# A change to a kernel

A Trainium2 kernel in raw Bass. Each change is traced through the code before it is run; then its result is given, and at the end why.

## The inputs

From the reference program:

~~~python
kernel_name = 'mk_conv_preact_d2_conv_nchw128_fa776f'
_drawn_inputs = setup_inputs
def setup_inputs(seed: int = 0):
    np.random.seed(seed)
    _w = jnp.asarray
    def _rec_inputs():
        import jax
        import jax.numpy as jnp
        _gk = jax.random.key(seed)
        x = -0.0003929 + 0.9999 * jax.random.normal(jax.random.fold_in(_gk, 1), (8, 128, 128, 128), jnp.float32)
        return x
    x = _rec_inputs()
    def _L0_conv_setup():
        import jax, jax.numpy as jnp
        import numpy as np
        HEADS = 4
        DIM_HEAD = 32
        DIM = 128
        HIDDEN = HEADS * DIM_HEAD
        key = jax.random.key(seed)
        k1, k2, k3, k4 = jax.random.split(key, 4)
        B, C, H, W = (8, DIM, 128, 128)
        x = jax.random.normal(k1, (B, C, H, W), dtype=jnp.float32)
        w_qkv = jax.random.normal(k2, (3 * HIDDEN, DIM), dtype=jnp.float32) * (1.0 / np.sqrt(DIM))
        w_out = jax.random.normal(k3, (DIM, HIDDEN), dtype=jnp.float32) * (1.0 / np.sqrt(HIDDEN))
        b_out = jax.random.normal(k4, (DIM,), dtype=jnp.float32) * 0.01
        return {'x': x, 'w_qkv': w_qkv, 'w_out': w_out, 'b_out': b_out}
    _L0_conv_all = _L0_conv_setup()
    _L0_conv_in = {k: v for k, v in _L0_conv_all.items() if k in ('w_qkv', 'w_out', 'b_out', )}
    del _L0_conv_all
    def _L1_conv_setup():
        import jax, jax.numpy as jnp
        import numpy as np
        K = 3
        OUT = 128
        PAD = K // 2
        key = jax.random.key(seed)
        k1, k2 = jax.random.split(key)
        x = jax.random.normal(k1, (32, 128, 56, 56), dtype=jnp.float32)
        weight = jax.random.normal(k2, (K * K * OUT, 128), dtype=jnp.float32) * 0.05
        return {'x': x, 'weight': weight}
    _L1_conv_all = _L1_conv_setup()
    _L1_conv_in = {k: v for k, v in _L1_conv_all.items() if k in ('weight', )}
    del _L1_conv_all
    return {
        "x": x,
        "L0_conv_w_qkv": _L0_conv_in["w_qkv"],
        "L0_conv_w_out": _L0_conv_in["w_out"],
        "L0_conv_b_out": _L0_conv_in["b_out"],
        "L1_conv_weight": _L1_conv_in["weight"],
    }
def setup_inputs(seed=0):
    import zlib
    import numpy as np
    out = dict(_drawn_inputs(seed))
    spreads = {}
    factors = {'L0_conv_b_out': 6.295}
    for name, (base, spread) in spreads.items():
        noise = np.random.default_rng([zlib.crc32(name.encode()), seed]).standard_normal(out[name].shape)
        drawn = base * np.exp(spread * noise) if base else spread * noise
        out[name] = jnp.asarray(drawn.astype(out[name].dtype))
    for name, factor in factors.items():
        out[name] = (out[name] * factor).astype(out[name].dtype)
    return out
~~~

## The kernel

This version passes the check below. Parts that the changes do not touch are left out, as marked.

~~~python
from contextlib import ExitStack
import numpy as np
import concourse.bass as bass
import concourse.mybir as mybir
IMAGES, CH, HEIGHT, WIDTH = 8, 128, 128, 128
PIXELS = HEIGHT * WIDTH
GROUPS = 32
HEADS = 4
KSIZE = 3
EPS = 1e-5
CHUNK = 512
TILES = PIXELS // CHUNK
SUB = CHUNK // 128
LOADS = 8
PER_LOAD = TILES // LOADS
CT = 2 * CHUNK
CTILES = PIXELS // CT
MACROS = CTILES // 2
PAIRS = CT // (2 * WIDTH)
UNITS = 4
M1, M2, M0, M3 = range(UNITS)
PADDED = WIDTH + 2
COLUMNS = (0, 2, 1)
ONES = 1
GRAM = ONES + CH
HUGE = 3.0e38
W_PIECES = [(M1, 0, 1), (M1, 1, 2), (M1, 2, 3), (M2, 0, 2), (M2, 2, 3), (M0, 0, 3), (M3, 0, 3)]
NEXT_UNIT_AT = 3
CHAIN = 4
ATTEND = range(2, 5)
PER_SLOT = 3
FIRST_PROJECTION = 20
PROJECTED = (3, 3, 3, 3, 3, 3, 3, 3, 3, 3, 2)
EARLY = (0, 3, 3, 2, 3, 3, 3, 3, 3, 3)
STATISTICS = (0, 2, 2, 2, 0)
# ... lines 36 to 45 left out
    slot = 4 * macro + tile - FIRST_PROJECTION
# ... lines 47 to 55 left out
def early_statistics(macro, tile):
    slot = 4 * macro + tile - FIRST_PROJECTION
    return range(sum(EARLY[:slot]), sum(EARLY[:slot + 1])) if 0 <= slot < len(EARLY) else ()
def build(nc, x, w_key, w_value, w_query, w_out, b_out, w_top, w_middle, w_bottom, identity, group_mean, head_mask, out):
    f32, f32r = mybir.dt.float32, mybir.dt.float32r
    ALU, ACT = mybir.AluOpType, mybir.ActivationFunctionType
    ctx = ExitStack()
    with ctx:
        def sb(name, shape, dt=f32):
            return ctx.enter_context(nc.sbuf_tensor(name, shape, dt))
        def ps(name, shape):
            return ctx.enter_context(nc.psum_tensor(name, shape, f32))
        def sem(name):
            return ctx.enter_context(nc.semaphore(name))
        x_img = sb("x_img", [CH, PIXELS])
        x1_img = sb("x1_img", [CH, PIXELS])
        t_rows = sb("t_rows", [CH, UNITS, PAIRS, WIDTH])
        win_hi = sb("win_hi", [CH, UNITS, PAIRS, PADDED], f32r)
        win_lo = sb("win_lo", [CH, UNITS, PAIRS, PADDED], f32r)
        wc_raw = sb("wc_raw", [CH, UNITS, KSIZE * CH])
        wc_g1 = sb("wc_g1", [CH, KSIZE * CH])
        wc_mid = sb("wc_mid", [CH, 2, CH])
        wc_hi = sb("wc_hi", [CH, UNITS, KSIZE * CH], f32r)
        wc_lo = sb("wc_lo", [CH, UNITS, KSIZE * CH], f32r)
        m1_sb = sb("m1_sb", [CH, CHUNK])
        out_stage = sb("out_stage", [CH, 2, CT])
        xc = sb("xc", [CH, 2, CHUNK])
        xs_hi = sb("xs_hi", [CH, 2, CHUNK], f32r)
        xs_lo = sb("xs_lo", [CH, 2, CHUNK], f32r)
        e_chunk = sb("e_chunk", [CH, 2, CHUNK])
        et = sb("et", [128, 2, SUB, CH])
        xt = sb("xt", [128, 2, SUB, GRAM])
        gram = sb("gram", [CH, GRAM])
        neg_max = sb("neg_max", [CH, 4])
        alpha = sb("alpha", [CH, 4])
        wk_raw = sb("wk_raw", [CH, CH])
        wv_sb = sb("wv_sb", [CH, CH])
        wq_sb = sb("wq_sb", [CH, CH])
        wo_sb = sb("wo_sb", [CH, CH])
        ident = sb("ident", [CH, CH])
        half_ident = sb("half_ident", [CH, CH])
        gmat = sb("gmat", [CH, CH])
        mask = sb("mask", [CH, CH])
        wk_tmp = sb("wk_tmp", [CH, CH])
        wk_hi = sb("wk_hi", [CH, CH], f32r)
        wk_lo = sb("wk_lo", [CH, CH], f32r)
        chain_sb = sb("chain_sb", [CH, CH])
        a_full = sb("a_full", [CH, CH])
        x_stats = sb("x_stats", [CH, TILES * 6])
        x1_stats = sb("x1_stats", [CH, TILES * 6])
        moments = sb("moments", [CH, 2, 2])
        shift = sb("shift", [CH, 1])
        x1_shift2 = sb("x1_shift2", [CH, 1])
        x1_mean = sb("x1_mean", [CH, 1])
        dev = sb("dev", [CH, 2])
        var_in = sb("var_in", [CH, 2])
        var_eps = sb("var_eps", [CH, 2])
        rstd = sb("rstd", [CH, 2])
        minus_half = sb("minus_half", [CH, 1])
        b_sb = sb("b_sb", [CH, 1])
        x1_bias = sb("x1_bias", [CH, 1])
        out_bias = sb("out_bias", [CH, 1])
        denom_inv = sb("denom_inv", [CH, 1])
        conv_ps = ps("conv_ps", [CH, 2, CHUNK])
        proj_ps = ps("proj_ps", [CH, 2, CHUNK])
        xt_ps = ps("xt_ps", [128, CHUNK])
        et_ps = ps("et_ps", [128, CHUNK])
        gram_ps = ps("gram_ps", [CH, CHUNK])
        small_ps = ps("small_ps", [CH, CHUNK])
        mean_ps, var_ps, mat_ps = small_ps[:, 0:1], small_ps[:, 4:5], small_ps[:, 128:128 + CH]
        weights_loaded = sem("weights_loaded")
        constants_set = sem("constants_set")
        x_loaded = [sem(f"x_loaded{g}") for g in range(LOADS)]
        stage_free = [sem(f"stage_free{s}") for s in range(2)]
        moments_ready = sem("moments_ready")
        mean_done = sem("mean_done")
        shift_ready = sem("shift_ready")
        var_in_ready = sem("var_in_ready")
        var_done = sem("var_done")
        var_eps_ready = sem("var_eps_ready")
        rstd_ready = sem("rstd_ready")
        start_set = sem("start_set")
        wk_ready = sem("wk_ready")
        xc_ready = sem("xc_ready")
        key_hi_ready = sem("key_hi_ready")
        key_lo_ready = sem("key_lo_ready")
        key_done = sem("key_done")
        max_ready = sem("max_ready")
        exp_ready = sem("exp_ready")
        alpha_ready = sem("alpha_ready")
        xt_done = sem("xt_done")
        et_done = sem("et_done")
        xt_ready = sem("xt_ready")
        et_ready = sem("et_ready")
        gram_done = sem("gram_done")
        gram_added = sem("gram_added")
        chain_in = sem("chain_in")
        chain_out = sem("chain_out")
# ... lines 154 to 158 left out
        win_hi_ready = sem("win_hi_ready")
        win_lo_ready = sem("win_lo_ready")
        wc_mid_ready = sem("wc_mid_ready")
        wc_hi_ready = sem("wc_hi_ready")
        wc_lo_ready = sem("wc_lo_ready")
        unit_done = sem("unit_done")
        m1_taken = sem("m1_taken")
        m2_taken = sem("m2_taken")
        y_made = sem("y_made")
        out_bias_ready = sem("out_bias_ready")
        weights_combined = sem("weights_combined")
        dve_settled = sem("dve_settled")
        DVE_STEPS = 7
        def x_chunk(j):
            return x_img[:, bass.ds(j * CHUNK, CHUNK)]
        def x1_chunk(j):
            return x1_img[:, bass.ds(j * CHUNK, CHUNK)]
        def rows(ap):
            return ap.rearrange("c (r w) -> c r w", w=WIDTH)
        def row_pairs(start, pairs=PAIRS):
            return x1_img[:, bass.ds(start, 2 * pairs * WIDTH)].rearrange("c (p two w) -> c two p w", two=2, w=WIDTH)
        def stage_rows(slot, which):
            return out_stage[:, slot, :].rearrange("c (p two w) -> c two p w", two=2, w=WIDTH)[:, which]
        def next_units(i, tile, last_round):
            t = 2 * i + tile // 2
            if tile % 2 == 0:
                return [(t, M0), (t, M3)]
            if last_round and tile == 3:
                return []
            return [(t + 1, M1), (t + 1, M2)]
        def places(work):
            if ("chain", 0) in work:
                return None, (4, 5), 4
            if not work or work[0][0] == "stats":
                return 0, (0, 0), 0
            if ("first", 0) in work:
                return 0, (2, 3), 3
            if ("scale",) in work:
                return 0, (1, 1), 1
            if ("mean",) in work:
                return 0, (1, 2), 2
            return {2: (0, (0, 1), 1), 3: (0, (0, 1), 2), 6: (1, (1, 2), 4)}.get(len(work), (0, (0, 0), 0))
        def known(t, value):
            return isinstance(t, int) and t == value
        def blocks(ap):
            return ap.rearrange("n (s c) -> n s c", c=CH)
        def image_steps(engine, macro_step, transition):
            def step(q, conv, attend):
                def macro(i):
                    macro_step(i, q, conv, attend)
# ... lines 209 to 226 left out
        def work_of(i, tile, attend):
            if not attend:
                return []
            if not isinstance(i, int):
                first = (i - ATTEND.start) * (4 * PER_SLOT)
                return [("attend", first + k, k) for k in range(PER_SLOT * tile, PER_SLOT * (tile + 1))]
            return attention_work(i, tile)
        def more(j, ahead):
            return not isinstance(j, int) or j + ahead < TILES
        block = ctx.enter_context(nc.Block())
        @block.sync
        def _(sp):
            def load(q, g):
                sp.dma_start(x_img[:, g * PER_LOAD * CHUNK:(g + 1) * PER_LOAD * CHUNK],
                             x[q, :, g * PER_LOAD * CHUNK:(g + 1) * PER_LOAD * CHUNK]).then_inc(x_loaded[g], 16)
            def reload(q, g):
                sp.wait_ge(proj_in_ready, TILES * (q - 1) + PER_LOAD * (g + 1))
                load(q, g)
            def store(p, u, slot):
                sp.wait_ge(y_made, 2 * CTILES * p + 2 * u + 2)
                sp.dma_start(out[p, :, bass.ds(u * CT, CT)], out_stage[:, slot, :]).then_inc(stage_free[slot], 16)
            def early_stores(p, count):
                with sp.Fori(0, count // 2) as v:
                    store(p, 2 * v, 0)
                    store(p, 2 * v + 1, 1)
# ... lines 252 to 255 left out
            def late(p, reloading):
                q = p + 2
                for what, n in [("s", 8), ("s", 9), ("r", 0), ("r", 1), ("s", 10), ("r", 2), ("s", 11), ("r", 3),
                                ("r", 4), ("s", 12), ("r", 5), ("s", 13), ("r", 6), ("r", 7), ("s", 14), ("s", 15)]:
                    if what == "s":
                        store(p, n, n % 2)
                    elif reloading:
                        reload(q, n)
# ... lines 264 to 272 left out
        def _(pe):
            def three(ps_out, w_hi, w_lo, m_hi, m_lo, start, stop):
                pe.matmul(ps_out, w_hi, m_hi, start=start, stop=False)
                pe.matmul(ps_out, w_hi, m_lo, start=False, stop=False)
                return pe.matmul(ps_out, w_lo, m_hi, start=False, stop=stop)
            def conv_part(p, i, tile, part, parts):
# ... lines 279 to 281 left out
                for unit, c in entries[len(entries) * part // parts:len(entries) * (part + 1) // parts]:
                    if c == 0:
# ... lines 284 to 286 left out
                        elif unit == M3:
                            pe.wait_ge(m2_taken, CTILES * p + t + 1)
                        elif not known(t, 0):
                            pe.wait_ge(y_made, 2 * (CTILES * p + t - 1) + unit - M1 + 1)
                    if known(t, 0):
                        for n, (piece_unit, c0, _) in enumerate(W_PIECES):
                            if (piece_unit, c0) == (unit, c):
                                pe.wait_ge(wc_lo_ready, len(W_PIECES) * p + n + 1)
                    w = slice(c * CH, (c + 1) * CH)
                    dx = COLUMNS[c]
                    last = three(rows(conv_ps[:, unit % 2, :]), wc_hi[:, unit, w], wc_lo[:, unit, w],
                                 win_hi[:, unit, :, dx:dx + WIDTH], win_lo[:, unit, :, dx:dx + WIDTH],
                                 c == 0, c == KSIZE - 1)
                    if c == KSIZE - 1:
                        last.then_inc(unit_done, 1)
            def key(q, j, slot):
                pe.wait_ge(key_lo_ready, TILES * q + j + 1)
                three(proj_ps[:, slot, :], wk_hi[:, :], wk_lo[:, :], xs_hi[:, slot, :], xs_lo[:, slot, :],
                      True, True).then_inc(key_done, 1)
            def turn_x(q, j, slot):
                pe.wait_ge(xc_ready, TILES * q + j + 1)
                if not (isinstance(j, int) and j == 0):
                    pe.wait_ge(xt_ready, TILES * q + j)
                for s in range(SUB):
                    last = pe.transpose(xt_ps[:, s * 128:(s + 1) * 128], xc[:, slot, s * 128:(s + 1) * 128], ident[:, :])
                last.then_inc(xt_done, 1)
            def turn_e(q, j, slot):
                pe.wait_ge(exp_ready, TILES * q + j + 1)
                if not (isinstance(j, int) and j == 0):
                    pe.wait_ge(et_ready, TILES * q + j)
                for s in range(SUB):
                    last = pe.transpose(et_ps[:, s * 128:(s + 1) * 128], e_chunk[:, slot, s * 128:(s + 1) * 128], ident[:, :])
                last.then_inc(et_done, 1)
            def gram_product(q, j, slot):
                pe.wait_ge(xt_ready, TILES * q + j + 1)
                pe.wait_ge(et_ready, TILES * q + j + 1)
                pe.wait_ge(gram_added, (TILES + 1) * q + j + 1)
                for s in range(SUB):
                    last = pe.matmul(gram_ps[:, 0:GRAM], et[:, slot, s, :], xt[:, slot, s, :],
                                     start=(s == 0), stop=(s == SUB - 1))
                last.then_inc(gram_done, 1)
            def chain(q, n):
                pe.wait_ge(chain_in, CHAIN * q + n + 1)
                if n == 0:
                    last = pe.transpose(mat_ps, gram[:, ONES:ONES + CH], ident[:, :])
                elif n == 1:
                    last = pe.matmul(mat_ps, wv_sb[:, :], chain_sb[:, :], start=True, stop=True)
                elif n == 2:
                    last = pe.matmul(mat_ps, chain_sb[:, :], wo_sb[:, :], start=True, stop=True)
                else:
                    last = pe.matmul(mat_ps, wq_sb[:, :], chain_sb[:, :], start=True, stop=True)
                last.then_inc(chain_out, 1)
            def project(q, j):
                if j == 0:
                    pe.wait_ge(a_ready, q + 1)
                pe.wait_ge(proj_in_ready, TILES * q + j + 1)
                if j >= 2:
                    pe.wait_ge(x1_ready, TILES * q + j - 1)
                pe.matmul(proj_ps[:, j % 2, :], a_full[:, :], xc[:, j % 2, :], start=True, stop=True).then_inc(proj_done, 1)
            def macro_step(i, q, conv, attend):
                for tile in range(4):
# ... lines 348 to 350 left out
                    for part in range(parts):
# ... lines 352 to 362 left out
                        elif w == ("first", 0):
                            pe.wait_ge(wk_ready, q + 1)
                            key(q, 0, 0)
                            turn_x(q, 0, 0)
# ... lines 367 to 378 left out
                        elif w[0] == "mean":
                            pe.wait_ge(moments_ready, 2 * q + norm + 1)
                            pe.matmul(mean_ps, gmat[:, :], moments[:, norm, 0:1], start=True, stop=True).then_inc(mean_done, 1)
                        elif w[0] == "variance":
                            pe.wait_ge(var_in_ready, 2 * q + norm + 1)
                            pe.matmul(var_ps, gmat[:, :], var_in[:, norm:norm + 1], start=True, stop=True).then_inc(var_done, 1)
            pe.wait_ge(weights_loaded, 16 * 11)
            pe.wait_ge(constants_set, 4)
            image_steps(pe, macro_step, lambda q, conv, attend: None)
        @block.scalar
        def _(act):
            for dst, src in ((ident, identity), (gmat, group_mean), (mask, head_mask), (wk_raw, w_key), (wv_sb, w_value),
                             (wq_sb, w_query), (wo_sb, w_out), (b_sb, b_out), (wc_raw[:, M0, :], w_top), (wc_g1, w_middle),
                             (wc_raw[:, M3, :], w_bottom)):
                act.dma_start(dst[:, :], src).then_inc(weights_loaded, 16)
            for slot in range(2):
                act.sem_inc(stage_free[slot], 16)
            def exp_chunk(q, j, k):
                act.wait_ge(max_ready, TILES * q + j + 1)
                act.activation(e_chunk[:, k % 2, :], proj_ps[:, k % 2, :], ACT.Exp, bias=neg_max[:, k % 4:k % 4 + 1],
                               scale=-1.0).then_inc(exp_ready, 1)
                act.activation(alpha[:, k % 4:k % 4 + 1], neg_max[:, (k - 1) % 4:(k - 1) % 4 + 1], ACT.Exp,
                               bias=neg_max[:, k % 4:k % 4 + 1], scale=-1.0).then_inc(alpha_ready, 1)
            def key_hi(q, j, slot):
                act.wait_ge(xc_ready, TILES * q + j + 1)
                if not (isinstance(j, int) and j < 2):
                    act.wait_ge(key_done, TILES * q + j - 1)
                act.activation(xs_hi[:, slot, :], xc[:, slot, :], ACT.Identity).then_inc(key_hi_ready, 1)
            def take_xt(q, j, slot):
                act.wait_ge(xt_done, TILES * q + j + 1)
                act.activation(xt[:, slot, :, ONES:GRAM], blocks(xt_ps[:, :]), ACT.Identity).then_inc(xt_ready, 1)
            def take_et(q, j, slot):
                act.wait_ge(et_done, TILES * q + j + 1)
                act.activation(et[:, slot, :, :], blocks(et_ps[:, :]), ACT.Identity).then_inc(et_ready, 1)
            def proj_in(q, j):
                if j >= 2:
                    act.wait_ge(proj_done, TILES * q + j - 1)
                else:
                    act.wait_ge(key_done, TILES * q + TILES - 1 + j)
                    act.wait_ge(xt_done, TILES * q + TILES - 1 + j)
                act.activation(xc[:, j % 2, :], x_chunk(j), ACT.Identity, bias=shift[:, 0:1]).then_inc(proj_in_ready, 1)
            def take_x1(q, conv, j):
                act.wait_ge(proj_done, TILES * q + j + 1)
                if conv:
                    act.wait_ge(rows_made, UNITS * (CTILES * (q - 1) + min((j + 1) // 2, CTILES - 1) + 1))
                act.activation(x1_chunk(j), proj_ps[:, j % 2, :], ACT.Identity, bias=x1_bias[:, 0:1]).then_inc(x1_ready, 1)
            def window_hi(p, t, unit, fresh=False):
                u = UNITS * (CTILES * p + t) + unit
                act.wait_ge(rows_made, u + 1)
                if not fresh:
                    act.wait_ge(unit_done, u - UNITS + 1)
                act.activation(win_hi[:, unit, :, 1:1 + WIDTH], t_rows[:, unit, :, :], ACT.Identity,
                               bias=x1_shift2[:, 0:1] if unit == M2 else 0.0).then_inc(win_hi_ready, 1)
            def take_m1(p, t):
                act.wait_ge(unit_done, UNITS * (CTILES * p + t) + M1 + 1)
                if not known(t, 0):
                    act.wait_ge(m2_taken, CTILES * p + t)
                act.activation(m1_sb[:, :], conv_ps[:, M1 % 2, :], ACT.Identity).then_inc(m1_taken, 1)
            def macro_step(i, q, conv, attend):
                last_round = isinstance(i, int) and i == MACROS - 1
                for tile in range(4):
                    work = work_of(i, tile, attend)
                    sums_at, windows_at, middle_at = places(work)
                    prepared = next_units(i, tile, last_round) if conv else []
                    for n, w in enumerate(work or [("rest",)]):
                        for (t, unit), at in zip(prepared, windows_at):
                            if n == at and not (known(t, 0) and unit == M0):
                                window_hi(q - 1, t, unit, fresh=known(t, 0))
                        if conv and n == middle_at and tile % 2 == 0:
                            take_m1(q - 1, 2 * i + tile // 2)
                        if w[0] == "attend":
                            j, k = w[1], w[2]
                            if more(j, 1):
                                take_xt(q, j + 1, (k + 1) % 2)
                            if more(j, 3):
                                key_hi(q, j + 3, (k + 3) % 2)
                            if more(j, 1):
                                take_et(q, j + 1, (k + 1) % 2)
                            if more(j, 2):
                                exp_chunk(q, j + 2, k + 2)
                        elif w[0] == "centre":
                            act.wait_ge(shift_ready, 2 * q + 1)
                            act.activation(xc[:, 0, :], x_chunk(0), ACT.Identity, bias=shift[:, 0:1]).then_inc(xc_ready, 1)
                            act.activation(xc[:, 1, :], x_chunk(1), ACT.Identity, bias=shift[:, 0:1]).then_inc(xc_ready, 1)
                        elif w[0] == "scale":
                            key_hi(q, 0, 0)
                            key_hi(q, 1, 1)
                        elif w == ("first", 0):
                            exp_chunk(q, 0, 0)
                            take_xt(q, 0, 0)
                        elif w == ("first", 1):
                            exp_chunk(q, 1, 1)
                            key_hi(q, 2, 0)
                        elif w == ("first", 2):
                            take_et(q, 0, 0)
                        elif w == ("chain", 0):
                            proj_in(q, 0)
                            proj_in(q, 1)
                        elif w[0] == "project":
                            take_x1(q, conv, w[1])
                            if more(w[1], 2):
                                proj_in(q, w[1] + 2)
            def transition(q, conv, attend):
                if attend:
                    window_hi(q, 0, M1, fresh=not conv)
                    act.wait_ge(shift_ready, 2 * q + 2)
                    window_hi(q, 0, M2, fresh=not conv)
                    act.wait_ge(rstd_ready, 2 * q + 2)
                    for n, (unit, c0, c1) in enumerate(W_PIECES):
                        w = slice(c0 * CH, c1 * CH)
                        if n == len(W_PIECES) - 1:
                            window_hi(q, 0, M0, fresh=not conv)
                        if conv:
                            act.wait_ge(unit_done, UNITS * (CTILES * q - 1) + unit + 1)
                        if unit in (M1, M2) and c0 == KSIZE - 1:
                            act.wait_ge(wc_mid_ready, 2 * q + unit - M1 + 1)
                            act.activation(wc_hi[:, unit, w], wc_mid[:, unit, :], ACT.Identity).then_inc(wc_hi_ready, 1)
                        else:
                            act.activation(wc_hi[:, unit, w], wc_raw[:, unit, w], ACT.Identity,
                                           scale=rstd[:, 1:2]).then_inc(wc_hi_ready, 1)
            act.wait_ge(constants_set, 4)
            act.wait_ge(weights_loaded, 16 * 11)
            image_steps(act, macro_step, transition)
        @block.vector
        def _(dve):
            steps = [0]
            def settle(q, instruction):
                steps[0] += 1
                instruction.then_inc(dve_settled, 1)
                dve.wait_ge(dve_settled, DVE_STEPS * q + steps[0])
            def group_norm(q, norm, stage):
                n = 2 * q + norm + 1
                if stage == "gather":
                    if norm == 0:
                        dve.memset(neg_max[:, 3:4], HUGE).then_inc(start_set, 1)
                    else:
                        dve.memset(gram[:, :], 0.0).then_inc(gram_added, 1)
                    dve.bn_aggr(moments[:, norm, :], (x1_stats if norm else x_stats)[:, :]).then_inc(moments_ready, 1)
                elif stage == "mean":
                    dve.wait_ge(mean_done, n)
                    dve.wait_ge(moments_ready, n)
                    if norm == 0:
                        dve.tensor_scalar(shift[:, :], mean_ps, -1.0, None, ALU.mult).then_inc(shift_ready, 1)
                    else:
                        dve.tensor_scalar(x1_shift2[:, :], mean_ps, -2.0, None, ALU.mult)
                        dve.tensor_copy(x1_mean[:, :], mean_ps).then_inc(shift_ready, 1)
                    settle(q, dve.tensor_tensor(dev[:, norm:norm + 1], moments[:, norm, 0:1], mean_ps, ALU.subtract))
                    dve.scalar_tensor_tensor(out=var_in[:, norm:norm + 1], in0=dev[:, norm:norm + 1],
                                             scalar=dev[:, norm:norm + 1], in1=moments[:, norm, 1:2],
                                             op0=ALU.mult, op1=ALU.add).then_inc(var_in_ready, 1)
                else:
                    dve.wait_ge(var_done, n)
                    dve.tensor_scalar(var_eps[:, norm:norm + 1], var_ps, EPS, None, ALU.add).then_inc(var_eps_ready, 1)
            def x_statistics(q, j):
                if j % PER_LOAD == 0:
                    dve.wait_ge(x_loaded[j // PER_LOAD], 16 * (q + 1))
                return dve.bn_stats(x_stats[:, 6 * j:6 * j + 6], x_chunk(j))
            def centre(q, j, slot):
                if not (isinstance(j, int) and j < 2):
                    dve.wait_ge(xt_done, TILES * q + j - 1)
                dve.tensor_scalar(xc[:, slot, :], x_chunk(j), shift[:, 0:1], None, ALU.add).then_inc(xc_ready, 1)
            def running_max(q, j, k):
                dve.wait_ge(key_done, TILES * q + j + 1)
                if not (isinstance(j, int) and j == 0):
                    dve.wait_ge(max_ready, TILES * q + j)
                dve.tensor_scalar(e_chunk[:, k % 2, :], proj_ps[:, k % 2, :], 1.0, neg_max[:, (k - 1) % 4:(k - 1) % 4 + 1],
                                  ALU.mult, ALU.min, accum_out=neg_max[:, k % 4:k % 4 + 1]).then_inc(max_ready, 1)
            def key_lo(q, j, slot):
                dve.wait_ge(key_hi_ready, TILES * q + j + 1)
                dve.tensor_tensor(xs_lo[:, slot, :], xc[:, slot, :], xs_hi[:, slot, :].bitcast(f32),
                                  ALU.subtract).then_inc(key_lo_ready, 1)
            def add_gram(q, j, k):
                dve.wait_ge(gram_done, TILES * q + j + 1)
                dve.wait_ge(alpha_ready, TILES * q + j + 1)
                dve.wait_ge(gram_added, (TILES + 1) * q + j + 1)
                dve.scalar_tensor_tensor(out=gram[:, :], in0=gram[:, :], scalar=alpha[:, k % 4:k % 4 + 1],
                                         in1=gram_ps[:, 0:GRAM], op0=ALU.mult, op1=ALU.add).then_inc(gram_added, 1)
            def window_lo(p, t, unit):
                dve.wait_ge(win_hi_ready, UNITS * (CTILES * p + t) + unit + 1)
                hi = win_hi[:, unit, :, 1:1 + WIDTH].bitcast(f32)
                lo = win_lo[:, unit, :, 1:1 + WIDTH]
                if unit == M2:
                    dve.scalar_tensor_tensor(out=lo, in0=t_rows[:, unit, :, :], scalar=x1_shift2[:, 0:1], in1=hi,
                                             op0=ALU.add, op1=ALU.subtract).then_inc(win_lo_ready, 1)
                else:
                    dve.tensor_tensor(lo, t_rows[:, unit, :, :], hi, ALU.subtract).then_inc(win_lo_ready, 1)
            def take_m2(p, t, slot, i):
                dve.wait_ge(unit_done, UNITS * (CTILES * p + t) + M2 + 1)
                dve.wait_ge(m1_taken, CTILES * p + t + 1)
                dve.wait_ge(stage_free[slot], 16 * (MACROS * p + i + 1))
                dve.tensor_tensor(stage_rows(slot, 0), rows(m1_sb[:, :]), rows(conv_ps[:, M2 % 2, :]), ALU.add)
                dve.tensor_tensor(stage_rows(slot, 1), rows(conv_ps[:, M2 % 2, :]), rows(m1_sb[:, :]),
                                  ALU.subtract).then_inc(m2_taken, 1)
            def finish_rows(p, t, slot, which):
                unit = M3 if which else M0
                dve.wait_ge(unit_done, UNITS * (CTILES * p + t) + unit + 1)
                dve.wait_ge(m2_taken, CTILES * p + t + 1)
                dve.wait_ge(out_bias_ready, p + 1)
                dve.scalar_tensor_tensor(out=stage_rows(slot, which), in0=rows(conv_ps[:, unit % 2, :]),
                                         scalar=out_bias[:, 0:1], in1=stage_rows(slot, which), op0=ALU.add,
                                         op1=ALU.add).then_inc(y_made, 1)
            def prepare_weights():
                dve.wait_ge(weights_loaded, 16 * 11)
                ends = wc_raw[:, M1, :]
                dve.tensor_tensor(ends, wc_raw[:, M0, :], wc_raw[:, M3, :], ALU.add).then_inc(weights_combined, 1)
                dve.wait_ge(weights_combined, 1)
                dve.tensor_tensor(wc_raw[:, M2, :], ends, wc_g1[:, :], ALU.add).then_inc(weights_combined, 1)
                dve.tensor_tensor(ends, ends, wc_g1[:, :], ALU.subtract).then_inc(weights_combined, 1)
                dve.wait_ge(weights_combined, 3)
                dve.tensor_scalar(wc_raw[:, M1:M2 + 1, :], wc_raw[:, M1:M2 + 1, :], 0.5, None,
                                  ALU.mult).then_inc(weights_combined, 1)
                dve.tensor_scalar(half_ident[:, :], ident[:, :], 0.5, None, ALU.mult).then_inc(weights_combined, 1)
                dve.wait_ge(weights_combined, 5)
            def start_attention(q):
                dve.wait_ge(weights_loaded, 16 * 11)
                dve.tensor_tensor(x1_bias[:, :], b_sb[:, :], shift[:, 0:1], ALU.subtract)
                dve.wait_ge(rstd_ready, 2 * q + 1)
                settle(q, dve.tensor_scalar(wk_tmp[:, :], wk_raw[:, :], rstd[:, 0:1], -1.0, ALU.mult, ALU.mult))
                settle(q, dve.tensor_copy(wk_hi[:, :], wk_tmp[:, :]))
                dve.tensor_tensor(wk_lo[:, :], wk_tmp[:, :], wk_hi[:, :].bitcast(f32), ALU.subtract).then_inc(wk_ready, 1)
                key_lo(q, 0, 0)
                key_lo(q, 1, 1)
            def chain(q, n, beside):
                if n == 0:
                    dve.wait_ge(gram_added, (TILES + 1) * (q + 1))
                    settle(q, dve.reciprocal(denom_inv[:, :], gram[:, 0:1]))
                    dve.tensor_scalar(gram[:, ONES:ONES + CH], gram[:, ONES:ONES + CH], denom_inv[:, 0:1], None,
                                      ALU.mult).then_inc(chain_in, 1)
                    beside()
                    dve.wait_ge(chain_out, CHAIN * q + 1)
                    dve.tensor_scalar(chain_sb[:, :], mat_ps, rstd[:, 0:1], None, ALU.mult).then_inc(chain_in, 1)
                elif n == 1:
                    dve.wait_ge(chain_out, CHAIN * q + 2)
                    dve.tensor_tensor(chain_sb[:, :], mat_ps, mask[:, :], ALU.mult).then_inc(chain_in, 1)
                elif n == 2:
                    dve.wait_ge(chain_out, CHAIN * q + 3)
                    dve.tensor_copy(chain_sb[:, :], mat_ps).then_inc(chain_in, 1)
                else:
                    dve.wait_ge(chain_out, CHAIN * q + 4)
                    dve.scalar_tensor_tensor(out=a_full[:, :], in0=mat_ps, scalar=rstd[:, 0:1], in1=ident[:, :],
                                             op0=ALU.mult, op1=ALU.add).then_inc(a_ready, 1)
            def macro_step(i, q, conv, attend):
                if known(i, 0):
# ... lines 622 to 624 left out
                for tile in range(4):
# ... lines 626 to 632 left out
                    def sums():
                        if conv and tile % 2 == 1:
                            take_m2(q - 1, t, slot, i)
                        elif conv and not known(t, 0):
                            finish_rows(q - 1, t - 1, 1 - slot, 1)
                    def convolution_part(n):
                        if n == sums_at:
                            sums()
                        for (ahead, unit), at in zip(prepared, windows_at):
                            if n == at and not (known(ahead, 0) and unit == M0):
                                window_lo(q - 1, ahead, unit)
                        if conv and n == middle_at and tile % 2 == 1:
                            finish_rows(q - 1, t, slot, 0)
                    for n, w in enumerate(work or [("rest",)]):
                        if w[0] != "attend":
                            convolution_part(n)
                        if w[0] == "stats":
                            j = w[1]
                            ins = x_statistics(q, j)
                            if j == TILES - 1:
                                settle(q, ins)
                        elif w[0] in ("gather", "mean", "variance"):
                            if last_round and w[0] == "variance":
                                window_lo(q, 0, M1)
                            group_norm(q, norm, w[0])
                        elif w[0] == "scale":
                            start_attention(q)
                        elif w == ("first", 0):
                            dve.wait_ge(start_set, q + 1)
                            running_max(q, 0, 0)
                            centre(q, 2, 0)
                        elif w == ("first", 1):
                            running_max(q, 1, 1)
                            key_lo(q, 2, 0)
                        elif w[0] == "attend":
                            j, k = w[1], w[2]
                            if more(j, 3):
                                centre(q, j + 3, (k + 3) % 2)
                            if more(j, 2):
                                running_max(q, j + 2, k + 2)
                            if more(j, 3):
                                key_lo(q, j + 3, (k + 3) % 2)
                            convolution_part(n)
                            add_gram(q, j, k)
                        elif w[0] == "chain":
                            if w[1] == 0 and not conv:
                                prepare_weights()
                            chain(q, w[1], sums)
                        elif w[0] == "project":
                            j = w[1]
                            dve.wait_ge(x1_ready, TILES * q + j + 1)
                            ins = dve.bn_stats(x1_stats[:, 6 * j:6 * j + 6], x1_chunk(j))
                            if j == TILES - 1:
                                settle(q, ins)
                                group_norm(q, 1, "gather")
                    if attend and isinstance(i, int) and not known(q, IMAGES - 1):
                        for j in early_statistics(i, tile):
                            x_statistics(q + 1, j)
            def transition(q, conv, attend):
                if attend:
                    dve.wait_ge(rstd_ready, 2 * q + 2)
                    for n, (unit, c0, c1) in enumerate(W_PIECES):
                        w = slice(c0 * CH, c1 * CH)
                        if n == 1:
                            centre_column = slice((KSIZE - 1) * CH, KSIZE * CH)
                            dve.scalar_tensor_tensor(out=wc_mid[:, M1, :], in0=wc_raw[:, M1, centre_column],
                                                     scalar=rstd[:, 1:2], in1=half_ident[:, :], op0=ALU.mult,
                                                     op1=ALU.subtract).then_inc(wc_mid_ready, 1)
                            dve.scalar_tensor_tensor(out=wc_mid[:, M2, :], in0=wc_raw[:, M2, centre_column],
                                                     scalar=rstd[:, 1:2], in1=half_ident[:, :], op0=ALU.mult,
# ... lines 703 to 710 left out
                        if c1 == KSIZE and unit in (M1, M2):
                            dve.wait_ge(wc_mid_ready, 2 * q + unit - M1 + 1)
                            dve.tensor_tensor(wc_lo[:, unit, w], wc_mid[:, unit, :], wc_hi[:, unit, w].bitcast(f32),
                                              ALU.subtract).then_inc(wc_lo_ready, 1)
                        else:
                            dve.scalar_tensor_tensor(out=wc_lo[:, unit, w], in0=wc_raw[:, unit, w], scalar=rstd[:, 1:2],
                                                     in1=wc_hi[:, unit, w].bitcast(f32), op0=ALU.mult,
                                                     op1=ALU.subtract).then_inc(wc_lo_ready, 1)
                    if conv:
                        dve.wait_ge(y_made, 2 * CTILES * q)
# ... lines 721 to 728 left out
        def _(pool):
# ... lines 730 to 734 left out
            def rstd_of(q, norm):
                pool.wait_ge(var_eps_ready, 2 * q + norm + 1)
                pool.tensor_tensor(rstd[:, norm:norm + 1], var_eps[:, norm:norm + 1], minus_half[:, :],
                                   ALU.pow).then_inc(rstd_ready, 1)
            def make_rows(p, t, unit, fresh=False):
# ... lines 740 to 743 left out
                if unit == M1:
                    pool.tensor_tensor(dst, here[:, 1], here[:, 0], ALU.subtract).then_inc(rows_made, 1)
                elif unit == M2:
                    pool.tensor_tensor(dst, here[:, 0], here[:, 1], ALU.add).then_inc(rows_made, 1)
                elif unit == M0 and known(t, 0):
                    pool.tensor_scalar(dst[:, 0, :], here[:, 1, 0], -1.0, x1_mean[:, 0:1], ALU.mult, ALU.add)
                    pool.tensor_tensor(dst[:, 1:, :], row_pairs(WIDTH, PAIRS - 1)[:, 0], here[:, 1, 1:],
                                       ALU.subtract).then_inc(rows_made, 1)
                elif unit == M0:
                    pool.tensor_tensor(dst, row_pairs(t * CT - WIDTH)[:, 0], here[:, 1], ALU.subtract).then_inc(rows_made, 1)
                elif known(t, CTILES - 1):
                    pool.tensor_scalar(dst[:, PAIRS - 1, :], here[:, 0, PAIRS - 1], -1.0, x1_mean[:, 0:1], ALU.mult, ALU.add)
                    pool.tensor_tensor(dst[:, 0:PAIRS - 1, :], here[:, 0, 1:], here[:, 0, 0:PAIRS - 1],
                                       ALU.subtract).then_inc(rows_made, 1)
                else:
                    pool.tensor_tensor(dst, row_pairs(t * CT + 2 * WIDTH)[:, 0], here[:, 0],
                                       ALU.subtract).then_inc(rows_made, 1)
            def macro_step(i, q, conv, attend):
                for tile in range(4):
                    if conv:
                        for t, unit in next_units(i, tile, known(i, MACROS - 1)):
                            if not (known(t, 0) and unit == M0):
                                make_rows(q - 1, t, unit, fresh=known(t, 0))
                    for w in work_of(i, tile, attend):
                        if w[0] == "variance" and i < MACROS - 1:
                            rstd_of(q, 0)
            def transition(q, conv, attend):
                if attend:
                    pool.wait_ge(x1_ready, TILES * q + CT // CHUNK)
                    make_rows(q, 0, M1, fresh=not conv)
                    make_rows(q, 0, M2, fresh=not conv)
                    rstd_of(q, 1)
                    make_rows(q, 0, M0, fresh=True)
            image_steps(pool, macro_step, transition)
_ORDER = ["x", "w_key", "w_value", "w_query", "w_out", "b_out", "w_top", "w_middle", "w_bottom", "identity", "group_mean", "head_mask"]
def kernel(x, L0_conv_w_qkv, L0_conv_w_out, L0_conv_b_out, L1_conv_weight):
# ... lines 780 to 800 left out
    args = [nc.dram_tensor(f"in_{n}", arrays[n].shape, mybir.dt.float32, kind="ExternalInput").ap() for n in _ORDER]
    args.append(nc.dram_tensor("out", (IMAGES, CH, PIXELS), mybir.dt.float32, kind="ExternalOutput").ap())
# ... lines 803 to 806 left out
~~~

## The check

Each version is built for the chip and then run in the instruction-level simulator with its race detector on. The run must end, and the outputs must be finite and agree with the reference within bounds. A version can fail by a data race, a semaphore race, a deadlock, NaN or inf, wrong values, a read of memory that it has not written, or a refusal by the build. The simulator fills memory that was never written with NaN and refuses most reads of bytes that still belong to an earlier tile.

## Change 1, to the kernel above

~~~diff
--- before.py
+++ after.py
@@ -80,8 +80,6 @@
         m1_sb = sb("m1_sb", [CH, CHUNK])
         out_stage = sb("out_stage", [CH, 2, CT])
         xc = sb("xc", [CH, 2, CHUNK])
-        xs_hi = sb("xs_hi", [CH, 2, CHUNK], f32r)
-        xs_lo = sb("xs_lo", [CH, 2, CHUNK], f32r)
         e_chunk = sb("e_chunk", [CH, 2, CHUNK])
         et = sb("et", [128, 2, SUB, CH])
         xt = sb("xt", [128, 2, SUB, GRAM])
@@ -96,9 +94,7 @@
         half_ident = sb("half_ident", [CH, CH])
         gmat = sb("gmat", [CH, CH])
         mask = sb("mask", [CH, CH])
-        wk_tmp = sb("wk_tmp", [CH, CH])
-        wk_hi = sb("wk_hi", [CH, CH], f32r)
-        wk_lo = sb("wk_lo", [CH, CH], f32r)
+        wk_now = sb("wk_now", [CH, CH])
         chain_sb = sb("chain_sb", [CH, CH])
         a_full = sb("a_full", [CH, CH])
         x_stats = sb("x_stats", [CH, TILES * 6])
@@ -137,8 +133,6 @@
         start_set = sem("start_set")
         wk_ready = sem("wk_ready")
         xc_ready = sem("xc_ready")
-        key_hi_ready = sem("key_hi_ready")
-        key_lo_ready = sem("key_lo_ready")
         key_done = sem("key_done")
         max_ready = sem("max_ready")
         exp_ready = sem("exp_ready")
@@ -168,7 +162,7 @@
         out_bias_ready = sem("out_bias_ready")
         weights_combined = sem("weights_combined")
         dve_settled = sem("dve_settled")
-        DVE_STEPS = 7
+        DVE_STEPS = 5
         def x_chunk(j):
             return x_img[:, bass.ds(j * CHUNK, CHUNK)]
         def x1_chunk(j):
@@ -300,9 +294,8 @@
                     if c == KSIZE - 1:
                         last.then_inc(unit_done, 1)
             def key(q, j, slot):
-                pe.wait_ge(key_lo_ready, TILES * q + j + 1)
-                three(proj_ps[:, slot, :], wk_hi[:, :], wk_lo[:, :], xs_hi[:, slot, :], xs_lo[:, slot, :],
-                      True, True).then_inc(key_done, 1)
+                pe.wait_ge(xc_ready, TILES * q + j + 1)
+                pe.matmul(proj_ps[:, slot, :], wk_now[:, :], xc[:, slot, :], start=True, stop=True).then_inc(key_done, 1)
             def turn_x(q, j, slot):
                 pe.wait_ge(xc_ready, TILES * q + j + 1)
                 if not (isinstance(j, int) and j == 0):
@@ -399,11 +392,6 @@
                                scale=-1.0).then_inc(exp_ready, 1)
                 act.activation(alpha[:, k % 4:k % 4 + 1], neg_max[:, (k - 1) % 4:(k - 1) % 4 + 1], ACT.Exp,
                                bias=neg_max[:, k % 4:k % 4 + 1], scale=-1.0).then_inc(alpha_ready, 1)
-            def key_hi(q, j, slot):
-                act.wait_ge(xc_ready, TILES * q + j + 1)
-                if not (isinstance(j, int) and j < 2):
-                    act.wait_ge(key_done, TILES * q + j - 1)
-                act.activation(xs_hi[:, slot, :], xc[:, slot, :], ACT.Identity).then_inc(key_hi_ready, 1)
             def take_xt(q, j, slot):
                 act.wait_ge(xt_done, TILES * q + j + 1)
                 act.activation(xt[:, slot, :, ONES:GRAM], blocks(xt_ps[:, :]), ACT.Identity).then_inc(xt_ready, 1)
@@ -450,8 +438,6 @@
                             j, k = w[1], w[2]
                             if more(j, 1):
                                 take_xt(q, j + 1, (k + 1) % 2)
-                            if more(j, 3):
-                                key_hi(q, j + 3, (k + 3) % 2)
                             if more(j, 1):
                                 take_et(q, j + 1, (k + 1) % 2)
                             if more(j, 2):
@@ -460,15 +446,11 @@
                             act.wait_ge(shift_ready, 2 * q + 1)
                             act.activation(xc[:, 0, :], x_chunk(0), ACT.Identity, bias=shift[:, 0:1]).then_inc(xc_ready, 1)
                             act.activation(xc[:, 1, :], x_chunk(1), ACT.Identity, bias=shift[:, 0:1]).then_inc(xc_ready, 1)
-                        elif w[0] == "scale":
-                            key_hi(q, 0, 0)
-                            key_hi(q, 1, 1)
                         elif w == ("first", 0):
                             exp_chunk(q, 0, 0)
                             take_xt(q, 0, 0)
                         elif w == ("first", 1):
                             exp_chunk(q, 1, 1)
-                            key_hi(q, 2, 0)
                         elif w == ("first", 2):
                             take_et(q, 0, 0)
                         elif w == ("chain", 0):
@@ -536,6 +518,7 @@
             def centre(q, j, slot):
                 if not (isinstance(j, int) and j < 2):
                     dve.wait_ge(xt_done, TILES * q + j - 1)
+                    dve.wait_ge(key_done, TILES * q + j - 1)
                 dve.tensor_scalar(xc[:, slot, :], x_chunk(j), shift[:, 0:1], None, ALU.add).then_inc(xc_ready, 1)
             def running_max(q, j, k):
                 dve.wait_ge(key_done, TILES * q + j + 1)
@@ -543,10 +526,6 @@
                     dve.wait_ge(max_ready, TILES * q + j)
                 dve.tensor_scalar(e_chunk[:, k % 2, :], proj_ps[:, k % 2, :], 1.0, neg_max[:, (k - 1) % 4:(k - 1) % 4 + 1],
                                   ALU.mult, ALU.min, accum_out=neg_max[:, k % 4:k % 4 + 1]).then_inc(max_ready, 1)
-            def key_lo(q, j, slot):
-                dve.wait_ge(key_hi_ready, TILES * q + j + 1)
-                dve.tensor_tensor(xs_lo[:, slot, :], xc[:, slot, :], xs_hi[:, slot, :].bitcast(f32),
-                                  ALU.subtract).then_inc(key_lo_ready, 1)
             def add_gram(q, j, k):
                 dve.wait_ge(gram_done, TILES * q + j + 1)
                 dve.wait_ge(alpha_ready, TILES * q + j + 1)
@@ -593,11 +572,7 @@
                 dve.wait_ge(weights_loaded, 16 * 11)
                 dve.tensor_tensor(x1_bias[:, :], b_sb[:, :], shift[:, 0:1], ALU.subtract)
                 dve.wait_ge(rstd_ready, 2 * q + 1)
-                settle(q, dve.tensor_scalar(wk_tmp[:, :], wk_raw[:, :], rstd[:, 0:1], -1.0, ALU.mult, ALU.mult))
-                settle(q, dve.tensor_copy(wk_hi[:, :], wk_tmp[:, :]))
-                dve.tensor_tensor(wk_lo[:, :], wk_tmp[:, :], wk_hi[:, :].bitcast(f32), ALU.subtract).then_inc(wk_ready, 1)
-                key_lo(q, 0, 0)
-                key_lo(q, 1, 1)
+                dve.tensor_scalar(wk_now[:, :], wk_raw[:, :], rstd[:, 0:1], -1.0, ALU.mult, ALU.mult).then_inc(wk_ready, 1)
             def chain(q, n, beside):
                 if n == 0:
                     dve.wait_ge(gram_added, (TILES + 1) * (q + 1))
@@ -663,15 +638,12 @@
                             centre(q, 2, 0)
                         elif w == ("first", 1):
                             running_max(q, 1, 1)
-                            key_lo(q, 2, 0)
                         elif w[0] == "attend":
                             j, k = w[1], w[2]
                             if more(j, 3):
                                 centre(q, j + 3, (k + 3) % 2)
                             if more(j, 2):
                                 running_max(q, j + 2, k + 2)
-                            if more(j, 3):
-                                key_lo(q, j + 3, (k + 3) % 2)
                             convolution_part(n)
                             add_gram(q, j, k)
                         elif w[0] == "chain":
~~~

### Trace

1. The diff, in order.
 - `xs_hi`, `xs_lo`, `wk_tmp`, `wk_hi`, `wk_lo` are dropped; `wk_now` (fp32, [128,128]) is added.
 - `key_hi_ready` and `key_lo_ready` go; `DVE_STEPS` goes from 7 to 5.
 - PE `key` waits on `xc_ready` and runs one fp32 matmul from `wk_now` and `xc` into `proj_ps[:, slot, :]`.
 - ACT `key_hi` and its calls in "scale", ("first", 1) and "attend" go.
 - DVE `centre` gains `key_done >= TILES*q + j - 1`.
 - DVE `key_lo` and its calls go, two in `start_attention`, one in ("first", 1), one in "attend".
 - `start_attention` writes `wk_now` in one instruction, which increments `wk_ready`.

2. Operands. `wk_now` and `xc` are both fp32 in SBUF, and 512 fp32 columns fill one bank. `project` already runs that shape with `a_full` and `xc`. `wk_now = wk_raw * rstd * -1` keeps the sign that `running_max` and `exp_chunk` expect. SBUF use shrinks.

3. Settle count. Printed settles per image were: last `x_statistics` 1, "mean" for two norms 2, `start_attention` 2, `chain` 0 one, last `project` 1, total 7. Two are removed, leaving 5, which equals the new constant. The reset of `steps` is in left-out lines; the arithmetic itself agrees.

4. Is `wk_now` written before use and not overwritten early? ("first", 0) on PE has `pe.wait_ge(wk_ready, q + 1)` before `key(q, 0, 0)`, and later keys follow on the same queue. For the next image, DVE has passed `key_done` for tile 31 in `running_max(q, 31, ...)` before rewriting it. Closed by those waits.

5. Does `centre` overwrite `xc` under a key matmul? For j = 2 it waits `key_done >= 32q+1`, so key 0 has read slot 0. For j = 10 it waits 32q+9, so key 8 is done. For j = 31 it waits 32q+30, so key 29 is done. `xt_done` covers the transpose. The new wait cannot hang: `running_max(j-2)`, issued earlier on DVE, already needed the same count. `proj_in` 0 and 1 wait `key_done` 32q+31 and 32q+32, covering keys 30 and 31.

6. Does key(j) overwrite `proj_ps` while its slot is still read? `running_max(j-2)` precedes `centre(j)` on DVE. The reader `exp_chunk(j-2)` was formerly ordered by `key_hi(j)`, later on ACT. Now it depends on PE having issued `turn_e(j-2)`, which waits `exp_ready` for that tile, before `key(j)`. The PE lines for "attend" and ("first", 1..2) are left out, so this neither closes nor fails here.

7. First tiles against the previous image: ACT's two `xc` writes in "centre" follow `take_x1(31)` on ACT, so `xc_ready` carries the order that frees `proj_ps` for keys 0 and 1.

8. Now the semaphore that took over, `xc_ready`. Its incrementers are ACT, twice per image, in "centre":
 `act.activation(xc[:, 0, :], ...).then_inc(xc_ready, 1)` and the same for `xc[:, 1, :]`; and DVE, in `centre(q, j, slot)` for j = 2 to 31. With q = 0 the intended values are 1 and 2 from ACT, 3 from DVE's `centre(0, 2, 0)`.

9. Question: what orders DVE's third increment after ACT's second? Formerly `start_attention` ended in `key_lo(q, 1, 1)`, with `dve.wait_ge(key_hi_ready, TILES * q + 2)`. That count came from ACT's `key_hi(q, 1, 1)`, which itself waited `xc_ready >= 2` and stood behind both ACT writes. So DVE knew the second increment had happened. That wait has been removed.

10. The waits left on DVE before `centre(0, 2, 0)`, taken one by one.
 - `rstd_ready >= 1` comes from Pool after `var_eps_ready`, which is DVE and PE work; ACT's "centre" is not in that chain.
 - `start_set >= 1` is DVE's own memset.
 - `running_max(0, 0, 0)` waits `key_done >= 1`: key 0 waited `wk_ready >= 1` and `xc_ready >= 1`, which is only ACT's first write.
 - `centre` waits `xt_done >= 1`: `turn_x(0, 0, 0)` waited `xc_ready >= 1`, again only the first.
 - the new `key_done >= 32*0 + 2 - 1 = 1` is the same key 0.
 None includes ACT's second activation.

11. Could image 0 have another path through the convolution, such as `window_lo` waiting on `win_hi_ready`? Image 0 has no previous image to convolve, and the code itself tests `not conv` for its first-image setup, so `prepared` is empty then. No such path is visible. ACT's queue keeps its own second write behind its first, but that says nothing to DVE.

12. Consequence: `xc_ready` may reach 2 by ACT's first plus DVE's `centre(2)`, while ACT's write of `xc[:, 1, :]` is unfinished. The waits for that value are `pe.wait_ge(xc_ready, TILES * q + j + 1)` at j = 1, in `key` and `turn_x`. Either increment can meet the one in `key`. Key 1 could then read `xc[:, 1, :]` before it is written. In typical timing ACT's second write ends long before key 0 and `running_max(0)`, so values would come out right, but the order is not established.

13. Later increments: `centre(3)` waits `xt_done >= 2`, hence after turn_x 1, and stays on one DVE queue. A wait for 3 needs all three. So the ambiguity sits at value 2 of each image, from image 0 on.

14. Other lost ACT waits: `exp_chunk(j+2)` still waits `max_ready`, after `add_gram(j-1)` on DVE, so the `alpha` ring of 4 is safe. `neg_max` reuse is held by `alpha_ready` in `add_gram`. `take_et` no longer sits behind `key_hi`, and leans on PE order of `turn_e(j+1)` after `gram_product(j-1)`, unseen.

15. Weighing: numerics, settle count and buffer reuse hold on printed lines; step 6 stays open. The unordered pair of `xc_ready` increments from ACT and DVE holds on every schedule and is met at the first tiles of image 0. The forecast is that the race detector objects to the semaphore, a wait for 2 that different increments can meet, ahead of the dependent read of `xc`.

Verdict before the run: it fails with a semaphore race (chance of passing: 17 in 100).

### Result

The version failed with a semaphore race.

~~~text
SemaphoreRace: DVE (I-6341) increments semaphore 121:xc_ready from 2 to 3 and is not ordered after PE (I-385)'s wait for it >= 2, which can be met by Activation (I-4205) (incremented it to 2) and also by this update: on hardware the wait may pass after either.
~~~

## Trying a fix

Steps 9, 10 and 12: DVE's 2-to-3 increment is `centre(0, 2, 0)`, Activation's is the second `xc` write, and PE waits for 2. DVE must wait for both writes. Step 6's open order, `exp_chunk(j-2)` before `key(j)`, is made explicit by an `exp_ready` wait.

~~~diff
--- before.py
+++ after.py
@@ -296,4 +296,6 @@
             def key(q, j, slot):
                 pe.wait_ge(xc_ready, TILES * q + j + 1)
+                if not (isinstance(j, int) and j < 2):
+                    pe.wait_ge(exp_ready, TILES * q + j - 1)
                 pe.matmul(proj_ps[:, slot, :], wk_now[:, :], xc[:, slot, :], start=True, stop=True).then_inc(key_done, 1)
             def turn_x(q, j, slot):
@@ -635,4 +637,5 @@
                         elif w == ("first", 0):
                             dve.wait_ge(start_set, q + 1)
+                            dve.wait_ge(xc_ready, TILES * q + 2)
                             running_max(q, 0, 0)
                             centre(q, 2, 0)
~~~

DVE's third increment now follows both increments that PE's wait counts, in every image. ACT's two writes need only `shift_ready`, so that wait can finish. For key j, `exp_ready` of 32q+j-1 means `exp_chunk(j-2)` is done; the removed `key_hi(j)` stood behind it as well, so no dependency cycle is expected. The main risk is another lost order in the left-out PE lines. Chance of passing: 87 in 100.

The patched version passed the check.

The run confirms that DVE's wait for both first writes removes the reported race; the patched version was not run on a chip. That wait cures the fault, but it also holds `running_max(q, 0, 0)`, where only `centre(q, 2, 0)` needs it. The `exp_ready` wait rests on left-out PE lines and no run tested it alone. "need only `shift_ready`" is too narrow: ACT's queue also passes `act.wait_ge(weights_loaded, 16 * 11)` first.

## Why change 1 failed

The rule that decides the case: a later increment is safe when it is ordered after the wait, or after the increments that the wait counted. It comes from how a wait for at least a count is met. The passing kernel had the second order through `key_lo(q, 1, 1)` and its `key_hi_ready` wait.

On a chip key 1 could read `xc[:, 1, :]` unfinished, since the order is really missing. ACT issues its second write straight after the first, so the window is narrow; harm was not run.

The trace in hindsight. Steps 9, 10 and 12 decided it.

Step 10's list, "taken one by one", is incomplete: it leaves out, among others, `x_loaded`, `moments_ready`, `mean_done`, `var_done`, the `dve_settled` waits and `weights_loaded` (`16 * 11` = 176). These come from DMAs, from DVE itself or from PE work before key 0, and none orders DVE after ACT's second "centre" write.

Recounts hold: settles 1+2+2+1+1 = 7, now 5; at j = 10 the wait is 32q+9.

Steps 6, 7, 11, 13 and 14 rest partly on left-out lines. Step 13's "of each image" is not established: once a convolution runs beside the attention, DVE's `window_lo` waits on ACT may order the two, and the message shows only image 0. The runs do not settle step 6's doubt about `proj_ps`: the failing run reported another fault, and the patched version adds an `exp_ready` wait at that place, so its pass does not tell whether the order was missing.

To carry over. When a change removes a stage whose waits tied two engines together, check every semaphore that both engines increment: each later increment is safe when it is still ordered after an intermediate wait or after the increments which that wait counts; giving each engine its own semaphore is another cure.
